# Message-passing edge loop: the per-edge destination and segment-cut rows are broadcast by the tensor engine instead of by DMA, with the PSUM banks of the loop reassigned

A Trainium2 kernel in raw Bass, reviewed for correctness before it was run.

## The reference

~~~python
import numpy as np
import jax
import jax.numpy as jnp
def _softmax(x, axis=-1):
    return jax.nn.softmax(x, axis=axis)
def _gelu(x):
    return jax.nn.gelu(x, approximate=True)
def _silu(x):
    return jax.nn.silu(x)
def _sigmoid(x):
    return jax.nn.sigmoid(x)
def _layernorm(x, axis=-1, eps=1e-05):
    m = jnp.mean(x, axis=axis, keepdims=True)
    v = jnp.var(x, axis=axis, keepdims=True)
    return (x - m) / jnp.sqrt(v + eps)
def _scatter_add(tgt, idx, src, axis=0):
    return tgt.at[idx].add(src)
def _segment_sum(src, seg, n):
    return jax.ops.segment_sum(src, seg, n)
kernel_name = 'mk_gnn_resnorm_d2_gnn_r8_02097e'
def setup_inputs(seed: int=0):
    np.random.seed(seed)
    _w = jnp.asarray
    def _rec_inputs():
        import jax
        import jax.numpy as jnp
        _gk = jax.random.key(seed)
        x = -0.000202 + 1 * jax.random.normal(jax.random.fold_in(_gk, 1), (12500, 128), jnp.float32)
        _s = jax.random.randint(jax.random.fold_in(_gk, 2), (100000,), 0, 12500, jnp.int32)
        _d = jax.random.randint(jax.random.fold_in(_gk, 3), (100000,), 0, 12500, jnp.int32)
        _loop = jnp.arange(12500, dtype=jnp.int32)
        src = jnp.concatenate([_s, _d, _loop])
        dst = jnp.concatenate([_d, _s, _loop])
        _o = jnp.argsort(dst, stable=True)
        src = src[_o]
        dst = dst[_o]
        edge_type_8 = jax.random.randint(jax.random.fold_in(_gk, 13), (212500,), 0, 8, jnp.int32)
        return (x, src, dst, edge_type_8)
    x, src, dst, edge_type_8 = _rec_inputs()
    def _L0_gnn_setup():
        import jax, jax.numpy as jnp
        import numpy as np
        N_NODES = 6250
        N_EDGES = 100000
        C_IN = 128
        HID = 128
        C_OUT = 128
        def _glorot(key, shape):
            fan_in, fan_out = shape
            lim = (6.0 / (fan_in + fan_out)) ** 0.5
            return jax.random.uniform(key, shape, jnp.float32, -lim, lim)
        def _edge_conv(x, src, dst, W1, b1, W2, b2, n_nodes):
            xi = x[dst]
            xj = x[src]
            m = jnp.concatenate([xi, xj - xi], axis=-1)
            h = jax.nn.relu(m @ W1 + b1) @ W2 + b2
            agg = jax.ops.segment_max(h, dst, num_segments=n_nodes)
            return jnp.where(jnp.isfinite(agg), agg, 0.0)
        key = jax.random.key(seed)
        ks = jax.random.split(key, 8)
        x = jax.random.normal(ks[0], (N_NODES, C_IN), jnp.float32)
        edge_index = jax.random.randint(ks[1], (2, N_EDGES), 0, N_NODES, jnp.int32)
        return {'x': x, 'edge_index': edge_index, 'W1_in': _glorot(ks[2], (2 * C_IN, HID)), 'b1_in': jnp.zeros((HID,), jnp.float32), 'W2_in': _glorot(ks[3], (HID, HID)), 'b2_in': jnp.zeros((HID,), jnp.float32), 'W1_hid': _glorot(ks[4], (2 * HID, HID)), 'b1_hid': jnp.zeros((HID,), jnp.float32), 'W2_hid': _glorot(ks[5], (HID, HID)), 'b2_hid': jnp.zeros((HID,), jnp.float32), 'W1_out': _glorot(ks[6], (2 * HID, HID)), 'b1_out': jnp.zeros((HID,), jnp.float32), 'W2_out': _glorot(ks[7], (HID, C_OUT)), 'b2_out': jnp.zeros((C_OUT,), jnp.float32)}
    _L0_gnn_all = _L0_gnn_setup()
    _L0_gnn_in = {k: v for k, v in _L0_gnn_all.items() if k in ('W1_in', 'b1_in', 'W2_in', 'b2_in', 'W1_hid', 'b1_hid', 'W2_hid', 'b2_hid', 'W1_out', 'b1_out', 'W2_out', 'b2_out')}
    del _L0_gnn_all
    def _L1_gnn_setup():
        import jax, jax.numpy as jnp
        import numpy as np
        N_NODES = 12500
        N_EDGES = 400000
        N_REL = 8
        EMB = 128
        key = jax.random.key(seed)
        k1, k2, k3, k4, k5 = jax.random.split(key, 5)
        node_emb = jax.random.normal(k1, (N_NODES, EMB), dtype=jnp.float32)
        weights = jax.random.normal(k2, (N_REL, EMB, EMB), dtype=jnp.float32)
        src = jax.random.randint(k3, (N_EDGES,), 0, N_NODES, dtype=jnp.int64 if jax.config.jax_enable_x64 else jnp.int32).astype(jnp.int64)
        rel = jax.random.randint(k4, (N_EDGES,), 0, N_REL).astype(jnp.int64)
        dst = jax.random.randint(k5, (N_EDGES,), 0, N_NODES).astype(jnp.int64)
        return {'node_emb': node_emb, 'weights': weights, 'src': src, 'rel': rel, 'dst': dst}
    _L1_gnn_all = _L1_gnn_setup()
    _L1_gnn_in = {k: v for k, v in _L1_gnn_all.items() if k in ('weights',)}
    del _L1_gnn_all
    return {'x': x, 'src': src, 'dst': dst, 'edge_type_8': edge_type_8, 'L0_gnn_W1_in': _L0_gnn_in['W1_in'], 'L0_gnn_b1_in': _L0_gnn_in['b1_in'], 'L0_gnn_W2_in': _L0_gnn_in['W2_in'], 'L0_gnn_b2_in': _L0_gnn_in['b2_in'], 'L0_gnn_W1_hid': _L0_gnn_in['W1_hid'], 'L0_gnn_b1_hid': _L0_gnn_in['b1_hid'], 'L0_gnn_W2_hid': _L0_gnn_in['W2_hid'], 'L0_gnn_b2_hid': _L0_gnn_in['b2_hid'], 'L0_gnn_W1_out': _L0_gnn_in['W1_out'], 'L0_gnn_b1_out': _L0_gnn_in['b1_out'], 'L0_gnn_W2_out': _L0_gnn_in['W2_out'], 'L0_gnn_b2_out': _L0_gnn_in['b2_out'], 'L1_gnn_weights': _L1_gnn_in['weights']}
def reference(x, src, dst, edge_type_8, L0_gnn_W1_in, L0_gnn_b1_in, L0_gnn_W2_in, L0_gnn_b2_in, L0_gnn_W1_hid, L0_gnn_b1_hid, L0_gnn_W2_hid, L0_gnn_b2_hid, L0_gnn_W1_out, L0_gnn_b1_out, L0_gnn_W2_out, L0_gnn_b2_out, L1_gnn_weights):
    import jax
    import jax.numpy as jnp
    def _L0_gnn_ref(x, edge_index, W1_in, b1_in, W2_in, b2_in, W1_hid, b1_hid, W2_hid, b2_hid, W1_out, b1_out, W2_out, b2_out):
        import jax, jax.numpy as jnp
        import numpy as np
        N_NODES = 6250
        N_EDGES = 100000
        C_IN = 128
        HID = 128
        C_OUT = 128
        def _glorot(key, shape):
            fan_in, fan_out = shape
            lim = (6.0 / (fan_in + fan_out)) ** 0.5
            return jax.random.uniform(key, shape, jnp.float32, -lim, lim)
        def _edge_conv(x, src, dst, W1, b1, W2, b2, n_nodes):
            xi = x[dst]
            xj = x[src]
            m = jnp.concatenate([xi, xj - xi], axis=-1)
            h = jax.nn.relu(m @ W1 + b1) @ W2 + b2
            agg = jax.ops.segment_max(h, dst, num_segments=n_nodes)
            return jnp.where(jnp.isfinite(agg), agg, 0.0)
        src, dst = (edge_index[0], edge_index[1])
        n = x.shape[0]
        x = _edge_conv(x, src, dst, W1_in, b1_in, W2_in, b2_in, n)
        x = jax.nn.relu(x)
        x = _edge_conv(x, src, dst, W1_hid, b1_hid, W2_hid, b2_hid, n)
        x = jax.nn.relu(x)
        x = _edge_conv(x, src, dst, W1_out, b1_out, W2_out, b2_out, n)
        return x
    def _L1_gnn_ref(node_emb, weights, src, rel, dst):
        import jax, jax.numpy as jnp
        import numpy as np
        N_NODES = 12500
        N_EDGES = 400000
        N_REL = 8
        EMB = 128
        n, e = node_emb.shape
        r = weights.shape[0]
        row = src + n * rel
        ones = jnp.ones(row.shape, dtype=node_emb.dtype)
        deg = jax.ops.segment_sum(ones, row, num_segments=r * n)
        inv = 1.0 / deg
        msg = node_emb[dst] * inv[row][:, None]
        agg = jax.ops.segment_sum(msg, row, num_segments=r * n)
        agg = agg.reshape(r, n, e)
        out = jnp.einsum('rij,rnj->ni', weights, agg)
        return jax.nn.relu(out)
    edge_index = jnp.stack([src, dst])
    x = _layernorm(x + _L0_gnn_ref(x, edge_index, L0_gnn_W1_in, L0_gnn_b1_in, L0_gnn_W2_in, L0_gnn_b2_in, L0_gnn_W1_hid, L0_gnn_b1_hid, L0_gnn_W2_hid, L0_gnn_b2_hid, L0_gnn_W1_out, L0_gnn_b1_out, L0_gnn_W2_out, L0_gnn_b2_out), axis=-1)
    x = _layernorm(x + _L1_gnn_ref(x, L1_gnn_weights, src, edge_type_8, dst), axis=-1)
    return x
_drawn_inputs = setup_inputs
def setup_inputs(seed=0):
    import zlib
    import numpy as np
    out = dict(_drawn_inputs(seed))
    spreads = {'L0_gnn_b1_in': (0.0, 0.1),
     'L0_gnn_b2_in': (0.0, 0.1),
     'L0_gnn_b1_hid': (0.0, 0.1),
     'L0_gnn_b2_hid': (0.0, 0.1),
     'L0_gnn_b1_out': (0.0, 0.1),
     'L0_gnn_b2_out': (0.0, 0.1)}
    factors = {}
    for name, (base, spread) in spreads.items():
        noise = np.random.default_rng([zlib.crc32(name.encode()), seed]).standard_normal(out[name].shape)
        drawn = base * np.exp(spread * noise) if base else spread * noise
        out[name] = jnp.asarray(drawn.astype(out[name].dtype))
    for name, factor in factors.items():
        out[name] = (out[name] * factor).astype(out[name].dtype)
    return out
~~~

## The kernel before

This version passed the check below.

Parts that the change does not touch are left out, as marked.

~~~python
from contextlib import ExitStack
import numpy as np
import concourse.bass as bass
from concourse import mybir
from concourse.alu_op_type import AluOpType as ALU
F32 = mybir.dt.float32
I32 = mybir.dt.int32
BF16 = mybir.dt.bfloat16
ACT = mybir.ActivationFunctionType
AX_X = mybir.AxisListType.X
PE_ENGINE = mybir.EngineType.PE
DVE_ENGINE = mybir.EngineType.DVE
P = 128
EPS = 1e-5
BIG = 3.3895313892515355e38
OUT_OF_BLOCK = 255
GT = 4
SL = 6
HG = 4
LG = 2 * HG
CB = 7
K = 3
WHY = "the block numbers are clamped to the table when they are made"
def gnn_kernel(nc, x, src, dst, etype, params, w_rel, out):
    N, C = x.shape
    E = dst.shape[0]
    R = w_rel.shape[0]
    assert C == P
    NB = -(-N // P)
    NT = -(-((E + NB * (P - 1)) // P) // (GT * LG)) * GT * LG
    NG = NT // GT
    NI = NG // SL
    REM = NG - NI * SL
    NL = NG // LG
    HT = HG * GT
    SENT = NT * P
    NQ = -(-NT // P)
    NTP = NQ * P
    ER = -(-(E + 1) // P)
    LC = -(-ER // P)
    ERP = P * LC
    NC = NB // CB
    NBT = NB + 1
    LAST = N - (NB - 1) * P
    NO_BLOCK = (NB + 2) * P
    TRASH = R * N
    W = P
    ZS = 2 * NL
    ZR = GT * 12 * -(-(TRASH + P) // (ZS * GT * 12))
    TR = ZR * ZS
    assert NB % CB == 0 and NB + 1 <= P and NB % 2 == 0 and NG % LG == 0
    ZP = 48
    assert ZR % ZP == 0
    TAIL = ERP * P + P - E
    dst_pad = nc.dram_tensor("dst_pad", (1 + E + TAIL,), I32).ap()
    src_pad = nc.dram_tensor("src_pad", (E + TAIL,), I32).ap()
    typ_pad = nc.dram_tensor("typ_pad", (E + TAIL,), I32).ap()
    row_dst = nc.dram_tensor("row_dst", (NTP, P), BF16).ap()
    row_cut = nc.dram_tensor("row_cut", (NTP, P), BF16).ap()
    row_key = nc.dram_tensor("row_key", (NTP, P), F32).ap()
    col_src = nc.dram_tensor("col_src", (P, NTP), I32).ap()
    col_end = nc.dram_tensor("col_end", (P, NTP), F32).ap()
    col_meta = nc.dram_tensor("col_meta", (P, NTP, 2), F32).ap()
    scan_rows = nc.dram_tensor("scan_rows", (NT * P + 1, P), F32).ap()
    blk_row = nc.dram_tensor("blk_row", (NQ, P), I32).ap()
    tab_b = nc.dram_tensor("tab_b", (NB * P, P), F32).ap()
    rel_tab = [nc.dram_tensor(f"rel_tab{k}", (TR, W), F32).ap() for k in range(K)]
    with ExitStack() as ctx:
        def sb(name, shape, dt=F32):
            return ctx.enter_context(nc.sbuf_tensor(name, shape, dt))
        def sem(name):
            return ctx.enter_context(nc.semaphore(name))
        ps = ctx.enter_context(nc.psum_tensor("ps", [P, 8, 512], F32))
        flat = ps[:, :, :].rearrange("p b c -> p (b c)")
        agg = sb("agg", [P, NBT * P])
        tab_a = sb("tab_a", [P, NBT * 3 * P], BF16)
        blocks = sb("blocks", [1, NTP], I32)
        ident = sb("ident", [P, P])
        iota = sb("iota", [P, P])
        below = sb("below", [P, P])
        pidx = sb("pidx", [P, 1])
        ones = sb("ones", [P, 1])
        ones_b = sb("ones_b", [P, 1], BF16)
        eps = sb("eps", [P, 1])
        zeros = sb("zeros", [P, ZR // ZP * W])
        trash_col = sb("trash_col", [P, 1])
        w1 = sb("w1", [P, 3, 2, P])
        w2 = sb("w2", [P, 3, P])
        wd = sb("wd", [P, 3, P])
        b1row = sb("b1row", [P, 3, P])
        b2col = sb("b2col", [P, 3])
        b2row = sb("b2row", [P, P])
        b2neg = sb("b2neg", [1, 3 * P])
        lane1 = sb("lane1", [P, 1], BF16)
        iota_b = sb("iota_b", [P, P], BF16)
        blk_col = sb("blk_col", [P, NQ])
        endrow = sb("endrow", [P, NB], I32)
        wr_t = sb("wr_t", [P, R, P])
        WORK = 10240
        work = sb("work", [P, WORK])
# ... lines 101 to 169 left out
        mv = [a.cut(CB * 2).rearrange("p (b s) -> p b s", s=2) for _ in range(2)]
        dev = [a.cut(CB) for _ in range(2)]
        inv_dev = [a.cut(CB) for _ in range(2)]
        off_dev = [a.cut(CB) for _ in range(2)]
        meta_o = [a.cut(P * 2) for _ in range(2)]
        end_o = [a.cut(P) for _ in range(2)]
        a = Area(agg, NBT * P)
        idx = [a.cut(HT, I32) for _ in range(2)]
        end_c = [a.cut(HT) for _ in range(2)]
        two = [a.cut(GT * 2 * P, BF16).rearrange("p (c e) -> p c e", c=2) for _ in range(LG)]
        rows = [a.cut(GT * P).rearrange("p (t f) -> p t f", f=P) for _ in range(LG)]
        hot_t = [a.cut(GT * P, BF16) for _ in range(2)]
        h1 = [a.cut(GT * P) for _ in range(2)]
        scan = [a.cut(GT * P) for _ in range(2)]
        h2e = [a.cut(GT * P) for _ in range(2)]
        ends = [a.cut(GT * P, BF16).rearrange("p (t n) -> p t n", n=P) for _ in range(2)]
        a = Area(work, WORK)
        a.at = 2 * CB * P
        end_at = a.cut(NTP)
        row_base = a.cut(NTP)
        row_t = a.cut(NTP)
        blk_hot = a.cut(NQ * NB).rearrange("p (q b) -> p q b", b=NB)
        no_edge = a.cut(NB)
# ... lines 193 to 242 left out
        s_mid = sem("s_mid")
        s_lo = sem("s_lo")
        s_neg = sem("s_neg")
        s_bf = sem("s_bf")
        s_bd = [sem(f"s_bd{k}") for k in range(2)]
        s_tv = sem("s_tv")
        s_idx = [sem(f"s_idx{k}") for k in range(2)]
        s_endc = [sem(f"s_endc{k}") for k in range(2)]
        s_two = [sem(f"s_two{k}") for k in range(LG)]
        s_rows = [sem(f"s_rows{k}") for k in range(LG)]
        s_st = [sem(f"s_st{k}") for k in range(2)]
        s_sent = sem("s_sent")
        s_found = sem("s_found")
        s_ecol = sem("s_ecol")
        s_base = sem("s_base")
        s_er = sem("s_er")
        s_et = sem("s_et")
        s_ec = sem("s_ec")
        s_g = [sem(f"s_g{k}") for k in range(2)]
        s_hot = sem("s_hot")
        s_p1 = sem("s_p1")
        s_h1 = sem("s_h1")
        s_p2 = sem("s_p2")
        s_scan = sem("s_scan")
        s_p3 = sem("s_p3")
        s_h2e = sem("s_h2e")
        s_ends = sem("s_ends")
        s_zero = sem("s_zero")
# ... lines 271 to 304 left out
        GP_PAD, GP_ALL = 3, 9
        SLOTS = LG
        PV_CONST = 14
        PV_FULL = PV_CONST + 2
        PV_WIN0 = PV_FULL + 2
        PV_START = PV_WIN0 + 4
        PV_TILES = PV_START + 4
        PV_PAST = PV_TILES + 4
        PV_BLK = PV_PAST + 6
        NW = 17
        WV = 4
        NVC = 4
        NVR = 4
        NVB = 1
        NVN = 2
# ... lines 320 to 327 left out
        class Lt:
            def __init__(self, l, i, k, d=0):
# ... lines 330 to 333 left out
                self.i = i + (k - d) // LG
                self.g = self.i * LG + self.k
                self.G = self.g + l * NG
                self.n = self.i + l * NL
                self.H = 2 * self.n + self.h
        def loop(eng, first, end):
            return nc.Fori(first, end, engines=[eng.engine], hint_back_edge=True)
        def after(eng, semaphore, value):
            if not (isinstance(value, int) and value <= 0):
                eng.wait_ge(semaphore, value)
        def blocked(ap):
            return ap.rearrange("p (b f) -> p b f", f=P)
        def part_view(c, h):
            return tab_a[:, bass.ds(c * (CB * 3 * P), CB * 3 * P)].rearrange(
                "p (b t f) -> p b t f", t=3, f=P)[:, :, h, :]
        def chunk_of(ap, c):
            return ap[:, bass.ds(c * CB * P, CB * P)]
        def uses(k):
            return GT * NG // K + (1 if k < GT * NG % K else 0)
        def ends_of(c):
            return [endrow[:, b:b + 1] for b in range(c * CB, (c + 1) * CB)]
        def body_groups(i):
            return [(i, k) for k in range(SL)]
        block = ctx.enter_context(nc.Block())
        @block.sync
        def _(sp):
            tick = lambda: sp.sem_inc(s_tick["sp"], 1)
# ... lines 361 to 365 left out
            sp.wait_ge(s_padd, 3 * 16)
            with nc.allow_non_contiguous_dma(reason="the last edge of each row of 128, once"):
                sp.dma_start(last_i, dst_pad[P:P + ERP * P].rearrange("(p c e) -> p c e", c=LC, e=P)[:, :, 0]
                             ).then_inc(s_last, 16)
# ... lines 370 to 385 left out
                sp.dma_start(blk_row.rearrange("q p -> p q"), blk_i).then_inc(s_blk, 16)
            sp.wait_ge(s_blk, 16)
            sp.dma_start(blocks[:, :], blk_row.rearrange("q p -> (q p)").rearrange("(a n) -> a n", a=1)
                         ).then_inc(s_blk, 16)
            with loop(sp, 0, NQ // 2) as i:
                sp.wait_ge(s_wo, i + 1)
                tick()
                for s in range(2):
                    q = 2 * i + s
                    sp.dma_start(row_dst[bass.ds(q * P, P), :], loc_b[s]).then_inc(s_store[s], 16)
                    sp.dma_start(row_cut[bass.ds(q * P, P), :], cut_b[s]).then_inc(s_store[s], 16)
                    sp.dma_start(row_key[bass.ds(q * P, P), :], key_f[s]).then_inc(s_store[s], 16)
                    sp.dma_start(col_meta[:, bass.ds(q * P, P), :].rearrange("p j f -> p (j f)"),
                                 meta_o[s]).then_inc(s_store[s], 16)
                    sp.dma_start(col_src[:, bass.ds(q * P, P)], src_o[s]).then_inc(s_store[s], 16)
                    sp.dma_start(col_end[:, bass.ds(q * P, P)], end_o[s]).then_inc(s_store[s], 16)
            def x_chunk(i, s, free, whole=True):
                c = 2 * i + s
                sp.wait_ge(free, c + 1)
                tick()
                if whole:
                    sp.dma_start(xin[s], x[bass.ds(c * CB * P, CB * P), :].rearrange("(b p) f -> p b f", p=P)
                                 ).then_inc(s_xin[s], 16)
                else:
                    c0 = (NC - 1) * CB * P
                    sp.dma_start(xin[s][:, 0:CB - 1, :],
# ... lines 412 to 420 left out
            for l in range(3):
                if l == 0:
# ... lines 423 to 432 left out
                    for s in range(2):
                        store_b(0, NC // 2 - 1, s)
                else:
                    with loop(sp, 0, NC // 2) as i:
                        for s in range(2):
                            store_b(l, i, s)
                sp.wait_ge(s_lo, NC * (l + 1) + 2)
                if l == 0:
                    for s in range(2):
                        sp.wait_ge(s_store[s], 96 * (NQ // 2))
                    sp.wait_ge(s_neg, 1)
                sp.dma_start(scan_rows[SENT:SENT + 1, :], b2neg[:, l * P:(l + 1) * P]).then_inc(s_sent, 16)
                def load_two(i, k):
                    at = Lt(l, i, k)
                    for c, of in enumerate((row_dst, row_cut)):
                        sp.dma_start(two[k][:, c, :], of[bass.ds(at.g * GT, GT), :].rearrange("t e -> (t e)")
                                     .partition_broadcast(P)).then_inc(s_two[k], 16)
                def store_body(i, following):
                    for k in range(LG):
                        at = Lt(l, i, k)
                        sp.wait_ge(s_h2e, at.G + 3)
                        tick()
                        sp.dma_start(scan_rows[bass.ds(at.g * GT * P, GT * P), :].rearrange("(p t) f -> p t f", t=GT),
                                     h2e[at.s].rearrange("p (t f) -> p t f", f=P)).then_inc(s_st[at.s], 16)
                        if following is not None:
                            load_two(following, k)
                if l == 0:
                    for k in range(LG):
                        load_two(0, k)
                with loop(sp, 0, NL - 1) as i:
                    store_body(i, i + 1)
                store_body(NL - 1, 0 if l < 2 else None)
            def root_x(i, s, whole=True):
                c = 2 * i + s
                sp.wait_ge(s_res, c + 1)
# ... lines 468 to 485 left out
            def load_keys(i, k):
                at = At(i, k)
                sp.wait_ge(s_rid, at.g + 1)
                tick()
                sp.dma_start(r_meta[k], col_meta[:, bass.ds(at.g * GT, GT), :]).then_inc(s_rl[k], 16)
                sp.dma_start(key_bc[k], row_key[bass.ds(at.g * GT, GT), :].rearrange("t e -> (t e)")
                             .partition_broadcast(P)).then_inc(s_rl[k], 16)
            with loop(sp, 0, NI) as i:
                for _, k in body_groups(i):
# ... lines 495 to 499 left out
            def load_parts(b, s):
                after(sp, s_add3, b - 1)
                tick()
                for k in range(K):
# ... lines 504 to 506 left out
                    else:
                        sp.dma_start(part[s][:, k, :], view[bass.ds(b * P, P), :]).then_inc(s_part[s], 16)
            def store_out(b, s):
                sp.wait_ge(s_fo, b + 1)
# ... lines 511 to 513 left out
                else:
                    sp.dma_start(out[bass.ds(b * P, P), :], y_out[s]).then_inc(s_out[s], 16)
            def last_step(b, s):
                if not isinstance(b, int) or b + 2 < NB:
# ... lines 518 to 532 left out
        def _(pool):
# ... lines 534 to 539 left out
            g.iota(iota[:, :], [[1, P]], base=0, channel_multiplier=0, **exact).then_inc(s_gp, 1)
            g.iota(pidx[:, :], [[0, 1]], base=0, channel_multiplier=1, **exact).then_inc(s_gp, 1)
            g.iota(thr_row, [[P, NBT]], base=0, channel_multiplier=0, **exact).then_inc(s_gp, 1)
            g.iota(thr_col, [[0, 1]], base=0, channel_multiplier=P, **exact).then_inc(s_gp, 1)
            g.iota(jbase, [[P * P, NQ]], base=0, channel_multiplier=P, **exact).then_inc(s_gp, 1)
            g.iota(iota_j, [[1, NTP]], base=0, channel_multiplier=0, **exact).then_inc(s_gp, 1)
            as_elements = lambda v: v.rearrange("(a n) -> a n", a=1)
            pool.wait_ge(s_padd, 3 * 16)
            pool.wait_ge(s_pv, PV_WIN0)
            g.indirect_dma_start(win_i, None, as_elements(dst_pad),
                                 bass.IndirectOffsetOnAxis(ap=win_at, axis=1)).then_inc(s_row0, 16)
            pool.wait_ge(s_pad, 4 * 16)
            with loop(pool, 0, NQ // 2) as i:
# ... lines 553 to 564 left out
            def gather_ends(l, c, s):
# ... lines 566 to 569 left out
                for b, rows_at in enumerate(ends_of(c)):
                    g.indirect_dma_start(xin[s][:, b, :], None, scan_rows,
                                         bass.IndirectOffsetOnAxis(ap=rows_at, axis=0)).then_inc(s_g[s], 16)
            pool.sem_inc(s_lo, 2)
            for l in range(3):
# ... lines 575 to 636 left out
        def _(pe):
# ... lines 638 to 642 left out
            pe.wait_ge(s_pv, PV_START)
            mm(ps[0:NB, 1, 0:1], step_mat[0:NBT, 0:NB], start, start=True, stop=True).then_inc(s_pt, 1)
            pe.wait_ge(s_pv, PV_TILES)
            mm(ps[0:NB, 2, 0:1], upto_mat[0:NB, 0:NB], nt_f, start=True, stop=True).then_inc(s_pt, 1)
            pe.wait_ge(s_pv, PV_PAST)
            for q in range(NQ):
# ... lines 649 to 660 left out
            def products(l, i, s, turn=None):
# ... lines 662 to 670 left out
                for b in range(CB):
                    last = mm(flat[:, 1024 + b * P:1024 + (b + 1) * P], xs[s][:, b * P:(b + 1) * P], w1[:, l, 1],
                              start=True, stop=True)
                last.then_inc(s_tb, 1)
            def turn_x(l, i, s, extra=0):
                if l == 0:
                    pe.wait_ge(s_xin[s], 16 * (i + 1) + extra)
                else:
                    pe.wait_ge(s_g[s], 16 * CB * ((l - 1) * (NC // 2) + i + 1))
                for b in range(CB):
                    last = tr(flat[:, 3072 + b * P:3072 + (b + 1) * P], xin[s][:, b, :], ident[:, :])
                last.then_inc(s_xt, 1)
            def step(l, i, k, lo=False, hi=False):
                live = lambda d: not ((lo and k < d) or (hi and k >= d))
                if live(0):
                    at = Lt(l, i, k)
                    _, blk = nc.values_load_multi_w_load_instructions(
                        blocks[0:1, bass.ds(at.g * GT, GT)], engines=[PE_ENGINE], min_val=0, max_val=NB,
                        skip_runtime_bounds_check_because=WHY)
                    pe.wait_ge(s_hot, at.G + 1)
                    pe.wait_ge(s_h1, at.G + 1)
                    pe.wait_ge(s_rows[at.k], 64 * (at.n + 1))
                    for t in range(GT):
                        to = ps[:, at.s, t * P:(t + 1) * P]
                        mm(to, rows[at.k][:, t, :], ident[:, :], is_transpose=True, start=True, stop=False)
                        for h in range(3):
                            last = mm(to, tab_a[:, bass.ds(blk[t] * (3 * P) + h * P, P)],
                                      hot_t[at.s][:, t * P:(t + 1) * P], start=False, stop=(h == 2))
                    last.then_inc(s_p1, 1)
                if live(1):
                    at = Lt(l, i, k, 1)
                    pe.wait_ge(s_h1, at.G + 3)
                    pe.wait_ge(s_scan, at.G + 1)
                    mm(ps[:, 2 + at.s, :], w2[:, l], h1[at.s], start=True, stop=True).then_inc(s_p2, 1)
                if l == 0 and live(1):
                    pe.wait_ge(s_ends, at.G + 3)
                    if at.j == 0:
                        pe.wait_ge(s_ecol, at.H + 1)
                    for t in range(GT):
                        last = mm(ps[:, 6 + at.h, at.j * GT + t:at.j * GT + t + 1], ends[at.s][:, t, :], lane1[:, :],
                                  start=True, stop=True)
                    last.then_inc(s_found, 1)
                if live(2):
                    at = Lt(l, i, k, 2)
                    pe.wait_ge(s_scan, at.G + 3)
                    pe.wait_ge(s_h2e, at.G + 1)
                    for t in range(GT):
                        last = tr(ps[:, 4 + at.s, t * P:(t + 1) * P], scan[at.s][:, t * P:(t + 1) * P], ident[:, :])
                    last.then_inc(s_p3, 1)
            def end_rows():
                pe.wait_ge(s_ec, 3)
                for q in range(NQ):
                    last = tr(flat[:, q * P:(q + 1) * P], end_at[:, q * P:(q + 1) * P], ident[:, :])
                last.then_inc(s_et, 1)
                pe.wait_ge(s_er, 3)
                for q in range(NQ):
                    last = mm(ps[:, 4, 0:NB], row_t[:, q * P:(q + 1) * P], blk_hot[:, q, :],
                              start=(q == 0), stop=(q == NQ - 1))
                last.then_inc(s_et, 1)
# ... lines 730 to 734 left out
            for l in range(3):
                turn_x(l, 0, 0)
                with loop(pe, 0, NC // 2 - 1) as i:
                    products(l, i, 0, turn=(l, i, 1))
                    products(l, i, 1, turn=(l, i + 1, 0))
                products(l, NC // 2 - 1, 0, turn=(l, NC // 2 - 1, 1, 16))
                products(l, NC // 2 - 1, 1)
                if l == 0:
                    pe.wait_ge(s_blk, 32)
                pe.wait_ge(s_lo, NC * (l + 1) + 2)
                for k in range(LG):
                    step(l, 0, k, lo=True)
                with loop(pe, 1, NL) as i:
                    for k in range(LG):
                        step(l, i, k)
                for k in range(2):
                    step(l, NL, k, hi=True)
                if l == 0:
                    end_rows()
            pe.wait_ge(s_lo, NC * 4 + 2)
            def rel_step(i, k, new=True, old=True):
                if new:
                    at = At(i, k)
                    pe.wait_ge(s_rh, at.g + 3)
                    pe.wait_ge(s_rs, at.g + 1)
                    for t in range(GT):
                        last = mm(ps[:, at.s, t * P:(t + 1) * P], hot_e[at.s][:, t, :], same[at.s][:, t, :],
                                  start=True, stop=True)
                    last.then_inc(s_ra, 1)
                if old:
# ... lines 765 to 812 left out
        def _(act):
            tick = lambda: act.sem_inc(s_tick["act"], 1)
            a_ = nc.scalar.activation
            def copy_chunk(l, i, s):
# ... lines 817 to 820 left out
                if l == 0:
                    a_(xs[s], flat[:, 3072:3072 + CB * P], ACT.Copy).then_inc(s_xs, 1)
                else:
                    a_(xs[s], flat[:, 3072:3072 + CB * P], ACT.Relu, bias=b2col[:, l - 1:l]).then_inc(s_xc, 1)
            def b_chunk(l, i, s):
                cc = l * NC + 2 * i + s
                act.wait_ge(s_tb, cc + 3)
                after(act, s_bd[s], 16 * (l * (NC // 2) + i))
                tick()
                a_(bout[s], flat[:, 1024:1024 + CB * P], ACT.Copy).then_inc(s_bf, 1)
            def high_part(l, i, s):
                c = 2 * i + s
                act.wait_ge(s_af, l * NC + c + 2)
                tick()
                of = afull[s] if l < 3 else chunk_of(agg, c)
                a_(part_view(c, 0), blocked(of), ACT.Copy).then_inc(s_hi, 1)
            def mid_part(l, i, s):
                c = 2 * i + s
                act.wait_ge(s_re, l * NC + c + 1)
                tick()
                a_(part_view(c, 1), blocked(afull[s]), ACT.Copy).then_inc(s_mid, 1)
            def root_chunk(i, s):
                act.wait_ge(s_y, 2 * i + s + 1)
                tick()
                a_(dev[s], mv[s][:, :, 1], ACT.Sqrt, bias=eps[:, :]).then_inc(s_dev, 1)
            def scale_chunk(i, s):
                c = 2 * i + s
# ... lines 848 to 852 left out
                last.then_inc(s_af, 1)
            def chunk_step(l, i, s, first=False, last=False):
                before = (i, 0) if s == 1 else (i - 1, 1)
                if not first and l < 3:
# ... lines 857 to 866 left out
            def chunks(l):
# ... lines 868 to 878 left out
                mid_part(l, NC // 2 - 1, 1)
            def load_idx(l, i, h, ends=False):
                act.dma_start(idx[h], col_src[:, bass.ds((i * 2 + h) * HT, HT)]).then_inc(s_idx[h], 16)
                if ends:
                    act.dma_start(end_c[h], col_end[:, bass.ds((i * 2 + h) * HT, HT)]).then_inc(s_endc[h], 16)
            def step(l, i, k, lo=False, hi=False, following=None, wrap=False):
                live = lambda d: not ((lo and k < d) or (hi and k >= d))
                if live(0):
                    at = Lt(l, i, k)
                    act.wait_ge(s_p1, at.G + 1 + SLOTS)
                    act.wait_ge(s_p2, at.G + 1)
                    a_(h1[at.s], ps[:, at.s, :], ACT.Relu).then_inc(s_h1, 1)
                    if at.j == HG - 1 and following is not None:
                        if l == 0:
                            act.wait_ge(s_ends, at.G + 3)
                            tick()
                        load_idx(l, following, at.h, ends=l == 0 and not wrap)
                if live(2):
                    at = Lt(l, i, k, 2)
                    act.wait_ge(s_p3, at.G + 3)
                    after(act, s_st[at.s], 16 * (HG * at.n + at.k // 2))
                    a_(h2e[at.s], ps[:, 4 + at.s, :], ACT.Copy).then_inc(s_h2e, 1)
            def clear(l, i, h):
                z = 2 * i + h
                act.dma_start(rel_tab[l][bass.ds(z * ZR, ZR), :].rearrange("(p r) w -> p (r w)", p=ZP),
                              zeros[0:ZP, :]).then_inc(s_ztab, 16)
            for q in (s_h1, s_h2e):
                act.sem_inc(q, 2)
            act.sem_inc(s_bf, 1)
            for l in range(3):
                if l == 0:
                    act.wait_ge(s_pv, PV_CONST)
                    act.wait_ge(s_w, NW * 16)
                chunks(l)
                act.wait_ge(s_lo, NC * (l + 1) + 2)
                for s in range(2):
                    act.wait_ge(s_bd[s], 8 * NC * (l + 1))
                if l == 0:
                    for s in range(2):
                        act.wait_ge(s_store[s], 96 * (NQ // 2))
                    for h in range(2):
                        load_idx(0, 0, h, ends=True)
                for k in range(LG):
                    step(l, 0, k, lo=True, following=1)
# ... lines 923 to 935 left out
                if l == 0:
                    act.wait_ge(s_et, 1)
                    a_(row_t, flat[:, 0:NTP], ACT.Copy).then_inc(s_er, 3)
            chunks(3)
            for q in (s_rs, s_rm):
                act.sem_inc(q, 2)
            act.wait_ge(s_lo, NC * 4 + 2)
            def rel_step(i, k, new=True, old=True):
                if new:
                    at = At(i, k)
                    act.wait_ge(s_ra, at.g + 3)
                    act.wait_ge(s_rb, at.g + 1)
                    a_(spread[at.s], ps[:, at.s, :], ACT.Copy).then_inc(s_rs, 1)
                if old:
                    at = At(i, k, 1)
# ... lines 951 to 953 left out
                    act.wait_ge(s_rb, at.g + 3)
                    a_(msg[at.k], ps[:, 2 + at.s, :].rearrange("p (t f) -> p t f", f=P), ACT.Copy).then_inc(s_rm, 1)
            for k in range(SL):
                rel_step(0, k, old=k > 0)
# ... lines 958 to 966 left out
            def turned(b, s):
                act.wait_ge(s_ft, b + 3)
                act.wait_ge(s_fm, b + 1)
                a_(mean_t[s], flat[:, s * 1024:(s + 1) * 1024], ACT.Copy).then_inc(s_fa, 1)
            def means(b, s):
                act.wait_ge(s_tot, b + 3)
# ... lines 973 to 978 left out
            def root(b, s):
                act.wait_ge(s_fy, b + 3)
                a_(o_dev[s], o_mv[s][:, 1:2], ACT.Sqrt, bias=eps[:, :]).then_inc(s_fd, 1)
            def last_step(b, s):
                if not isinstance(b, int) or b >= 2:
# ... lines 984 to 998 left out
        def _(dve):
# ... lines 1000 to 1063 left out
            def windows(i):
                for s in range(2):
                    last = v.tensor_copy(win_from[s], from_i[:, bass.ds(2 * i + s, 1)])
                last.then_inc(s_from, 1)
            def edge_pair(i, last=False):
                n = [0]
                def stage(*parts):
# ... lines 1071 to 1073 left out
                    n[0] += 1
                    end.then_inc(s_wv, 1)
                    dve.wait_ge(s_wv, i * WV + n[0])
                    tick()
# ... lines 1078 to 1111 left out
                for s in range(2):
                    v.tensor_copy(src_o[s], ps[:, 6 + s, 0:P])
                    v.tensor_copy(end_o[s], ps[:, 6 + s, P:2 * P])
                    end = v.tensor_copy(meta_o[s].rearrange("p (j f) -> p f j", f=2),
                                        ps[:, 6 + s, 2 * P:4 * P].rearrange("p (f j) -> p f j", f=2))
                end.then_inc(s_wo, 1)
                assert n[0] == WV
            windows(0)
# ... lines 1120 to 1123 left out
            for s in range(2):
                dve.wait_ge(s_store[s], 96 * (NQ // 2))
            dve.wait_ge(s_blk, 32)
            for q in (s_scan, s_ends, s_ecol):
# ... lines 1128 to 1137 left out
            def remainder(l, i, s):
# ... lines 1139 to 1143 left out
                of = afull[s] if l < 3 else chunk_of(agg, c)
                v.tensor_tensor(blocked(afull[s]), blocked(of), part_view(c, 0), ALU.subtract).then_inc(s_re, 1)
            def low_part(l, i, s):
                c = 2 * i + s
                dve.wait_ge(s_mid, l * NC + c + 1)
                tick()
                v.tensor_tensor(part_view(c, 2), blocked(afull[s]), part_view(c, 1), ALU.subtract
                                ).then_inc(s_lo, 1)
            def table_step(l, i, s, last=False):
                cc = l * NC + 2 * i + s
                dve.wait_ge(s_ta, cc + 1)
                dve.wait_ge(s_lo, cc + 1)
                tick()
                v.tensor_tensor(blocked(afull[s]), blocked(flat[:, 0:CB * P]),
                                b1row[:, l:l + 1, :].to_broadcast([P, CB, P]), ALU.add).then_inc(s_af, 1)
                if l > 0 and not last:
                    guard(l, *((i, 1) if s == 0 else (i + 1, 0)))
                remainder(l, i, s)
                if l > 0 and not (isinstance(cc, int) and cc == l * NC):
                    low_part(l, *((i, 0) if s == 1 else (i - 1, 1)))
            def step(l, i, k, lo=False, hi=False):
                live = lambda d: not ((lo and k < d) or (hi and k >= d))
                if live(0):
                    at = Lt(l, i, k)
                    dve.wait_ge(s_two[at.k], 32 * (at.n + 1))
                    dve.wait_ge(s_p1, at.G - 1 + SLOTS)
                    v.tensor_scalar(hot_t[at.s], two[at.k][:, 0, :], pidx[:, 0:1], None, ALU.is_equal).then_inc(s_hot, 1)
                    if l == 0:
                        if at.j == 0:
                            dve.wait_ge(s_endc[at.h], 16 * (at.n + 1))
                        dve.wait_ge(s_found, at.G + 1)
                        for t in range(GT):
                            col = at.j * GT + t
                            last = v.tensor_scalar(ends[at.s][:, t, :], iota_b[:, :], end_c[at.h][:, col:col + 1], None,
                                                   ALU.is_equal)
                        last.then_inc(s_ends, 1)
                if live(2):
                    at = Lt(l, i, k, 2)
                    dve.wait_ge(s_p2, at.G + 3)
                    dve.wait_ge(s_p3, at.G + 1)
                    dve.wait_ge(s_scan, at.G + 2)
                    v.tensor_tensor_scan(scan[at.s], two[at.k][:, 1, :], ps[:, 2 + at.s, :],
                                         scan[1 - at.s][:, GT * P - 1:GT * P], ALU.min, ALU.max).then_inc(s_scan, 1)
                    if l == 0 and at.j == HG - 1:
                        dve.wait_ge(s_found, at.G + 3)
                        tick()
                        v.tensor_copy(end_at[:, bass.ds((at.i * 2 + at.h) * HT, HT)], ps[:, 6 + at.h, 0:HT]
                                      ).then_inc(s_ecol, 1)
            def end_rows():
                dve.wait_ge(s_base, 1)
                dve.wait_ge(s_ecol, 2 * NL + 2)
                for q in range(NQ):
                    last = v.tensor_scalar(blk_hot[:, q, :], iota[:, 0:NB], blk_col[:, q:q + 1], None, ALU.is_equal)
                last.then_inc(s_ec, 1)
                v.scalar_tensor_tensor(out=row_base, in0=end_at, scalar=0.0, in1=row_base, op0=ALU.is_gt, op1=ALU.mult
                                       ).then_inc(s_ec, 1)
                dve.wait_ge(s_ec, 2)
                v.scalar_tensor_tensor(out=end_at, in0=end_at, scalar=float(GT), in1=row_base, op0=ALU.mult, op1=ALU.add
                                       ).then_inc(s_ec, 1)
                dve.wait_ge(s_et, 2)
                v.tensor_scalar(no_edge, ps[:, 4, 0:NB], 0.0, float(SENT + 1), ALU.is_equal, ALU.mult
                                ).then_inc(s_ec, 1)
                dve.wait_ge(s_ec, 4)
                v.scalar_tensor_tensor(out=endrow[:, :], in0=ps[:, 4, 0:NB], scalar=-1.0, in1=no_edge, op0=ALU.add,
                                       op1=ALU.add).then_inc(s_er, 3)
            for l in range(3):
# ... lines 1210 to 1220 left out
                if l == 0:
                    dve.wait_ge(s_lo, NC + 2)
                    dve.wait_ge(s_tb, NC + 2)
                    for s in range(2):
                        dve.wait_ge(s_bd[s], 8 * NC)
                    v.memset(end_at, 0.0).then_inc(s_zero, 1)
                dve.wait_ge(s_p3, NG * l + 2)
                v.memset(scan[1][:, GT * P - 1:GT * P], 0.0).then_inc(s_zero, 1)
                dve.wait_ge(s_zero, l + 2)
                for k in range(LG):
# ... lines 1231 to 1238 left out
            dve.sem_inc(s_res, 2)
            def norm_chunk(i, s, first=False, last=False):
                c = 2 * i + s
                dve.wait_ge(s_g[s], 16 * CB * (2 * (NC // 2) + i + 1))
# ... lines 1243 to 1252 left out
                ch(v.copy_predicated(got, bad, zeros[:, 0:CB * P]))
                dve.wait_ge(s_xin[s], 16 * (NC // 2 + i + 1 + (1 if s == 1 else 0) * (1 if last else 0) + (1 if s == 1 else 0)))
                tick()
                v.tensor_tensor(resid[s], got, xs[s], ALU.add).then_inc(s_res, 1)
# ... lines 1257 to 1261 left out
                for b in range(CB):
                    end = v.bn_aggr(mv[s][:, b, :], st6[:, b, :])
                end.then_inc(s_y, 1)
                before = (i, 0) if s == 1 else (i - 1, 1)
                if not first:
# ... lines 1267 to 1291 left out
            dve.sem_inc(s_rid, SL)
            def rel_group(i, k, lo):
                at = At(i, k)
                m = [0]
# ... lines 1296 to 1388 left out
_LAYERS = ("in", "hid", "out")
_INS = ["x", "src", "dst", "edge_type_8"] + [
    f"L0_gnn_{p}_{l}" for l in _LAYERS for p in ("W1", "b1", "W2", "b2")] + ["L1_gnn_weights"]
def kernel(**inputs):
# ... lines 1393 to 1398 left out
    for name in _INS:
        a = _np.ascontiguousarray(inputs[name])
        arrays[f"in_{name}"] = a
        aps[name] = nc.dram_tensor(f"in_{name}", a.shape, _mybir.dt.from_np(a.dtype), kind="ExternalInput").ap()
    n, c = inputs["x"].shape
    out = nc.dram_tensor("out_0", (n, c), _mybir.dt.float32, kind="ExternalOutput").ap()
# ... lines 1405 to 1409 left out
~~~

## The change

Each group of four edge tiles needs its local destinations and its scan cuts on all 128 partitions. Instead of two partition-broadcast DMAs per group, the new code stores both in one DRAM tensor `row_two`, loads a single row onto partition 0 or 32, and spreads it with a one-row matmul against ones. Destinations land in bank 6, where VectorE compares them directly. Cuts land in bank 7, and ScalarE copies them to `cut_s` in bf16 for the scan. To free those banks, layer 0 turns its scan results through bank 4 alone and collects segment ends in bank 5.

~~~diff
--- before.py
+++ after.py
@@ -54,10 +54,9 @@
     TAIL = ERP * P + P - E
     dst_pad = nc.dram_tensor("dst_pad", (1 + E + TAIL,), I32).ap()
     src_pad = nc.dram_tensor("src_pad", (E + TAIL,), I32).ap()
     typ_pad = nc.dram_tensor("typ_pad", (E + TAIL,), I32).ap()
-    row_dst = nc.dram_tensor("row_dst", (NTP, P), BF16).ap()
-    row_cut = nc.dram_tensor("row_cut", (NTP, P), BF16).ap()
+    row_two = nc.dram_tensor("row_two", (NTP, 2, P), BF16).ap()
     row_key = nc.dram_tensor("row_key", (NTP, P), F32).ap()
     col_src = nc.dram_tensor("col_src", (P, NTP), I32).ap()
     col_end = nc.dram_tensor("col_end", (P, NTP), F32).ap()
     col_meta = nc.dram_tensor("col_meta", (P, NTP, 2), F32).ap()
@@ -79,9 +78,9 @@
         iota = sb("iota", [P, P])
         below = sb("below", [P, P])
         pidx = sb("pidx", [P, 1])
         ones = sb("ones", [P, 1])
-        ones_b = sb("ones_b", [P, 1], BF16)
+        ones_b = sb("ones_b", [33, P], BF16)
         eps = sb("eps", [P, 1])
         zeros = sb("zeros", [P, ZR // ZP * W])
         trash_col = sb("trash_col", [P, 1])
         w1 = sb("w1", [P, 3, 2, P])
@@ -175,9 +174,11 @@
         end_o = [a.cut(P) for _ in range(2)]
         a = Area(agg, NBT * P)
         idx = [a.cut(HT, I32) for _ in range(2)]
         end_c = [a.cut(HT) for _ in range(2)]
-        two = [a.cut(GT * 2 * P, BF16).rearrange("p (c e) -> p c e", c=2) for _ in range(LG)]
+        twos = a.cut(LG // 2 * GT * 2 * P, BF16, 33).rearrange("p (k t c e) -> p k t c e", t=GT, c=2, e=P)
+        two = [twos[32 * (k % 2):32 * (k % 2) + 1, k // 2] for k in range(LG)]
+        cut_s = [a.cut(GT * P, BF16) for _ in range(2)]
         rows = [a.cut(GT * P).rearrange("p (t f) -> p t f", f=P) for _ in range(LG)]
         hot_t = [a.cut(GT * P, BF16) for _ in range(2)]
         h1 = [a.cut(GT * P) for _ in range(2)]
         scan = [a.cut(GT * P) for _ in range(2)]
@@ -248,8 +249,11 @@
         s_tv = sem("s_tv")
         s_idx = [sem(f"s_idx{k}") for k in range(2)]
         s_endc = [sem(f"s_endc{k}") for k in range(2)]
         s_two = [sem(f"s_two{k}") for k in range(LG)]
+        s_dstb = sem("s_dstb")
+        s_cutb = sem("s_cutb")
+        s_cuts = sem("s_cuts")
         s_rows = [sem(f"s_rows{k}") for k in range(LG)]
         s_st = [sem(f"s_st{k}") for k in range(2)]
         s_sent = sem("s_sent")
         s_found = sem("s_found")
@@ -347,8 +351,12 @@
             return tab_a[:, bass.ds(c * (CB * 3 * P), CB * 3 * P)].rearrange(
                 "p (b t f) -> p b t f", t=3, f=P)[:, :, h, :]
         def chunk_of(ap, c):
             return ap[:, bass.ds(c * CB * P, CB * P)]
+        def turn_one(l):
+            return 1 if l == 0 else 0
+        def turn_bank(l, at):
+            return 4 if l == 0 else 4 + at.s
         def uses(k):
             return GT * NG // K + (1 if k < GT * NG % K else 0)
         def ends_of(c):
             return [endrow[:, b:b + 1] for b in range(c * CB, (c + 1) * CB)]
@@ -391,10 +399,10 @@
                 sp.wait_ge(s_wo, i + 1)
                 tick()
                 for s in range(2):
                     q = 2 * i + s
-                    sp.dma_start(row_dst[bass.ds(q * P, P), :], loc_b[s]).then_inc(s_store[s], 16)
-                    sp.dma_start(row_cut[bass.ds(q * P, P), :], cut_b[s]).then_inc(s_store[s], 16)
+                    sp.dma_start(row_two[bass.ds(q * P, P), 0, :], loc_b[s]).then_inc(s_store[s], 16)
+                    sp.dma_start(row_two[bass.ds(q * P, P), 1, :], cut_b[s]).then_inc(s_store[s], 16)
                     sp.dma_start(row_key[bass.ds(q * P, P), :], key_f[s]).then_inc(s_store[s], 16)
                     sp.dma_start(col_meta[:, bass.ds(q * P, P), :].rearrange("p j f -> p (j f)"),
                                  meta_o[s]).then_inc(s_store[s], 16)
                     sp.dma_start(col_src[:, bass.ds(q * P, P)], src_o[s]).then_inc(s_store[s], 16)
@@ -443,11 +451,10 @@
                     sp.wait_ge(s_neg, 1)
                 sp.dma_start(scan_rows[SENT:SENT + 1, :], b2neg[:, l * P:(l + 1) * P]).then_inc(s_sent, 16)
                 def load_two(i, k):
                     at = Lt(l, i, k)
-                    for c, of in enumerate((row_dst, row_cut)):
-                        sp.dma_start(two[k][:, c, :], of[bass.ds(at.g * GT, GT), :].rearrange("t e -> (t e)")
-                                     .partition_broadcast(P)).then_inc(s_two[k], 16)
+                    sp.dma_start(two[k], row_two[bass.ds(at.g * GT, GT), :, :].rearrange("(a t) c e -> a t c e", a=1)
+                                 ).then_inc(s_two[k], 16)
                 def store_body(i, following):
                     for k in range(LG):
                         at = Lt(l, i, k)
                         sp.wait_ge(s_h2e, at.G + 3)
@@ -679,9 +686,16 @@
                     pe.wait_ge(s_g[s], 16 * CB * ((l - 1) * (NC // 2) + i + 1))
                 for b in range(CB):
                     last = tr(flat[:, 3072 + b * P:3072 + (b + 1) * P], xin[s][:, b, :], ident[:, :])
                 last.then_inc(s_xt, 1)
-            def step(l, i, k, lo=False, hi=False):
+            def ones_of(k):
+                return ones_b[32 * (k % 2):32 * (k % 2) + 1, :]
+            def spread_dst(l, i, k):
+                at = Lt(l, i, k)
+                pe.wait_ge(s_two[at.k], 16 * (at.n + 1))
+                after(pe, s_hot, at.G)
+                mm(ps[:, 6, :], ones_of(at.k), two[at.k][:, :, 0, :], start=True, stop=True).then_inc(s_dstb, 1)
+            def step(l, i, k, lo=False, hi=False, end=False):
                 live = lambda d: not ((lo and k < d) or (hi and k >= d))
                 if live(0):
                     at = Lt(l, i, k)
                     _, blk = nc.values_load_multi_w_load_instructions(
@@ -696,27 +710,32 @@
                         for h in range(3):
                             last = mm(to, tab_a[:, bass.ds(blk[t] * (3 * P) + h * P, P)],
                                       hot_t[at.s][:, t * P:(t + 1) * P], start=False, stop=(h == 2))
                     last.then_inc(s_p1, 1)
+                    if not end:
+                        following = Lt(l, i, k, -1)
+                        spread_dst(l, following.i, following.k)
                 if live(1):
                     at = Lt(l, i, k, 1)
                     pe.wait_ge(s_h1, at.G + 3)
                     pe.wait_ge(s_scan, at.G + 1)
                     mm(ps[:, 2 + at.s, :], w2[:, l], h1[at.s], start=True, stop=True).then_inc(s_p2, 1)
+                    pe.wait_ge(s_cuts, at.G + 2)
+                    mm(ps[:, 7, :], ones_of(at.k), two[at.k][:, :, 1, :], start=True, stop=True).then_inc(s_cutb, 1)
                 if l == 0 and live(1):
                     pe.wait_ge(s_ends, at.G + 3)
                     if at.j == 0:
                         pe.wait_ge(s_ecol, at.H + 1)
                     for t in range(GT):
-                        last = mm(ps[:, 6 + at.h, at.j * GT + t:at.j * GT + t + 1], ends[at.s][:, t, :], lane1[:, :],
-                                  start=True, stop=True)
+                        col = at.h * HT + at.j * GT + t
+                        last = mm(ps[:, 5, col:col + 1], ends[at.s][:, t, :], lane1[:, :], start=True, stop=True)
                     last.then_inc(s_found, 1)
                 if live(2):
                     at = Lt(l, i, k, 2)
                     pe.wait_ge(s_scan, at.G + 3)
-                    pe.wait_ge(s_h2e, at.G + 1)
+                    pe.wait_ge(s_h2e, at.G + 1 + turn_one(l))
                     for t in range(GT):
-                        last = tr(ps[:, 4 + at.s, t * P:(t + 1) * P], scan[at.s][:, t * P:(t + 1) * P], ident[:, :])
+                        last = tr(ps[:, turn_bank(l, at), t * P:(t + 1) * P], scan[at.s][:, t * P:(t + 1) * P], ident[:, :])
                     last.then_inc(s_p3, 1)
             def end_rows():
                 pe.wait_ge(s_ec, 3)
                 for q in range(NQ):
@@ -741,13 +760,16 @@
                 products(l, NC // 2 - 1, 1)
                 if l == 0:
                     pe.wait_ge(s_blk, 32)
                 pe.wait_ge(s_lo, NC * (l + 1) + 2)
+                spread_dst(l, 0, 0)
                 for k in range(LG):
                     step(l, 0, k, lo=True)
-                with loop(pe, 1, NL) as i:
+                with loop(pe, 1, NL - 1) as i:
                     for k in range(LG):
                         step(l, i, k)
+                for k in range(LG):
+                    step(l, NL - 1, k, end=k == LG - 1)
                 for k in range(2):
                     step(l, NL, k, hi=True)
                 if l == 0:
                     end_rows()
@@ -892,18 +914,23 @@
                         if l == 0:
                             act.wait_ge(s_ends, at.G + 3)
                             tick()
                         load_idx(l, following, at.h, ends=l == 0 and not wrap)
+                if live(1):
+                    at = Lt(l, i, k, 1)
+                    act.wait_ge(s_cutb, at.G + 1)
+                    act.wait_ge(s_scan, at.G + 1)
+                    a_(cut_s[at.s], ps[:, 7, :], ACT.Copy).then_inc(s_cuts, 1)
                 if live(2):
                     at = Lt(l, i, k, 2)
                     act.wait_ge(s_p3, at.G + 3)
                     after(act, s_st[at.s], 16 * (HG * at.n + at.k // 2))
-                    a_(h2e[at.s], ps[:, 4 + at.s, :], ACT.Copy).then_inc(s_h2e, 1)
+                    a_(h2e[at.s], ps[:, turn_bank(l, at), :], ACT.Copy).then_inc(s_h2e, 1)
             def clear(l, i, h):
                 z = 2 * i + h
                 act.dma_start(rel_tab[l][bass.ds(z * ZR, ZR), :].rearrange("(p r) w -> p (r w)", p=ZP),
                               zeros[0:ZP, :]).then_inc(s_ztab, 16)
-            for q in (s_h1, s_h2e):
+            for q in (s_h1, s_h2e, s_cuts):
                 act.sem_inc(q, 2)
             act.sem_inc(s_bf, 1)
             for l in range(3):
                 if l == 0:
@@ -1164,11 +1191,11 @@
             def step(l, i, k, lo=False, hi=False):
                 live = lambda d: not ((lo and k < d) or (hi and k >= d))
                 if live(0):
                     at = Lt(l, i, k)
-                    dve.wait_ge(s_two[at.k], 32 * (at.n + 1))
+                    dve.wait_ge(s_dstb, at.G + 1)
                     dve.wait_ge(s_p1, at.G - 1 + SLOTS)
-                    v.tensor_scalar(hot_t[at.s], two[at.k][:, 0, :], pidx[:, 0:1], None, ALU.is_equal).then_inc(s_hot, 1)
+                    v.tensor_scalar(hot_t[at.s], ps[:, 6, :], pidx[:, 0:1], None, ALU.is_equal).then_inc(s_hot, 1)
                     if l == 0:
                         if at.j == 0:
                             dve.wait_ge(s_endc[at.h], 16 * (at.n + 1))
                         dve.wait_ge(s_found, at.G + 1)
@@ -1181,14 +1208,15 @@
                     at = Lt(l, i, k, 2)
                     dve.wait_ge(s_p2, at.G + 3)
                     dve.wait_ge(s_p3, at.G + 1)
                     dve.wait_ge(s_scan, at.G + 2)
-                    v.tensor_tensor_scan(scan[at.s], two[at.k][:, 1, :], ps[:, 2 + at.s, :],
+                    dve.wait_ge(s_cuts, at.G + 3)
+                    v.tensor_tensor_scan(scan[at.s], cut_s[at.s], ps[:, 2 + at.s, :],
                                          scan[1 - at.s][:, GT * P - 1:GT * P], ALU.min, ALU.max).then_inc(s_scan, 1)
                     if l == 0 and at.j == HG - 1:
                         dve.wait_ge(s_found, at.G + 3)
                         tick()
-                        v.tensor_copy(end_at[:, bass.ds((at.i * 2 + at.h) * HT, HT)], ps[:, 6 + at.h, 0:HT]
+                        v.tensor_copy(end_at[:, bass.ds((at.i * 2 + at.h) * HT, HT)], ps[:, 5, at.h * HT:(at.h + 1) * HT]
                                       ).then_inc(s_ecol, 1)
             def end_rows():
                 dve.wait_ge(s_base, 1)
                 dve.wait_ge(s_ecol, 2 * NL + 2)
~~~

## The check

The check is the build for the chip, then a run in the instruction-level simulator with its race detector on. The run must end, and the outputs must be finite and agree with the reference within bounds. The ways it can end:

A. it passes
B. a data race: two accesses to the same memory (SBUF, PSUM or DRAM) that nothing orders, a PSUM bank conflict among them
C. a semaphore race: a wait that different increments can meet, or an increment or clear that is not ordered with a wait and can change what the wait sees
D. deadlock or hang: instructions wait on each other for ever, whether the build finds the cycle, the simulator stops, or the run times out
E. NaN or inf turns up in an output or on the way
F. wrong values: finite, but they differ from the reference by more than the check allows
G. a read of memory that was never written or still holds another tile's data, or an access out of bounds
H. the build refuses the kernel: no space, an operand or instruction that the hardware rules do not allow, or a check of the builder such as low-precision accumulation
I. the chip stops the program with an error

## The review, before the run

**Sizes.** E = 212500 gives NT = 1760, NG = 440, NL = 55, HT = 16. The `agg` area now needs 64 + 2048 + 512 + 4096 + 512 + 3·1024 + 512 = 10816 of 12672 words. Keeping all eight rows on one partition would have needed 12864, which explains partitions 0 and 32.

**`row_two` and `two`.** There are still six stores per q, so `96 * (NQ // 2)` holds. One DMA per load matches `16 * (at.n + 1)`. A reload follows `s_h2e >= G+3`. That implies p3, scan, `cut_s` and the cut matmul of the same group, so both PE reads are over. Safe.

**Bank 6.** `after(pe, s_hot, at.G)` means hot(G-1) has read the bank. VectorE waits `s_dstb >= G+1`. The spreads are one before the loop, then one per step except the last: 440 per layer. Safe.

**Bank 7 and `cut_s`.** `s_cuts` starts at 2. PE waits G+2 (copy G-1 done), ScalarE waits `s_cutb >= G+1`, and VectorE waits `s_cuts >= G+3`. ScalarE's `s_scan >= G+1` means scan(G-2) has released that half of `cut_s`. Safe.

**Bank 4 in layer 0.** `at.G + 1 + turn_one(l)` becomes G+2, so h2e(G-1) has been read. Between layers, the stores and gathers order the change to two banks. Safe.

**Bank 5 in layer 0.** This place deserves the least trust. The halves used to occupy banks `6 + at.h`; now both sit in bank 5 at columns `at.h * HT`. The wait was not changed: `if at.j == 0: pe.wait_ge(s_ecol, at.H + 1)`. With its offset of 2, it guards the copy two halves back, the one with the same columns.

Take G' as the last group of half H.
- VectorE copies `ps[:, 5, at.h * HT:(at.h + 1) * HT]` in its step G'+2, after scan(G') and after `s_found >= G'+3`.
- PE writes found(G'+1), the first columns of half H+1, in its own step G'+2. It has by then waited for hot(G'+2), ends(G'+1), scan(G'-1), cut_s(G') and `s_ecol >= H+2`. That last value covers copies only through H-1.
- None of these orders the write after copy(H), and copy(H) waits only for found(G').

PE can therefore write bank 5 while VectorE reads bank 5 on the same partitions. The columns differ, but the Trainium skill's PSUM page says different columns of one bank and quadrant still collide and that software must guard by bank. The next write, found(G'+2), is ordered by hot(G'+3). The gap is exactly one write per half, about 109 times in layer 0. Waiting for `H + 2` at `j == 0` would close it.

**Deadlock.** In step G, PE needs hot(G), h1(G-1), cut_s(G-2), ends(G-1) and scan(G-2). Each follows from PE work already issued in steps up to G. No cycle was found, and the tail steps cover the last group on all three engines.

**Numerics and reads.** A contraction over one row reproduces bf16 values exactly, including 255 and BIG, which is the largest finite bf16. All 16 columns of a half are written before the copy. `ones_b` is presumably set among the initial constants, before PE's `PV_START` wait.

**Build.** Lines not shown leave three things open: whether `cut` takes a third argument, whether `ones_b` has another user, and whether matmul accepts a `[1, 4, 128]` moving operand against a `[128, 512]` output. PE also gains eight unrolled register loads per layer. Each looks likely to be fine.

If races are tracked only by overlapping bytes, bank 5 passes. If they are tracked by bank, it does not.

Chances: A 28, B 56, C 2, D 3, E 1, F 2, G 1, H 6, I 1.

Forecast: B

## The result

The version failed with a data race.

~~~text
PsumBankConflict: PSUM bank conflict (core 0): PE WRITE(ps) and the earlier DVE READ(ps) both use PSUM bank 5, partitions 0-31, and nothing orders them: the earlier instruction is DVE instruction #385 and engine PE is only synchronized with DVE instructions through #379. Two engines may not access one 2048-byte PSUM bank within the same 32-partition quadrant at the same time, reads included and whether or not their bytes overlap (here partitions 0-127 on DVE and 0-127 on PE): the bank is one single-ported RAM per partition and the hardware does not arbitrate. On trn2 the NEFF runs to completion and NRT reports TRAINIUM_NC_ERROR_TYPE_PSUM_COLLISION (NRT_EXEC_COMPLETED_WITH_ERR, code 1004), a colliding read can return corrupted data and a colliding Activation or DVE write is mostly dropped; measured for every pairing of a PE write, an Activation read or write and a DVE read or write in one block, clean across quadrants and across banks. Order the two with a semaphore wait, or put them on different banks. (neuron-cc's scheduler fences such pairs, in a pass concourse does not run; Tile serializes the accesses to each PSUM bank.)
Prior Instruction I-16482 : DVE TensorCopy out=[dt.float32@work_set+1792:[[10240, 128], [1, 16]]] in=[dt.float32@ps_set+2560:[[4096, 128], [1, 16]]]  update:S[s_ecol]++1
Current Instruction I-4082 :  PE Matmult wait:S[s_ecol]>=2 out=[dt.float32@ps_set+2576:[[4096, 128], [1, 1]]] in=[dt.bfloat16@lane1_set:[[1, 128], [1, 1]], dt.bfloat16@agg_set+20608:[[25344, 128], [1, 128]]] start_tensor_calc=True stop_tensor_calc=True tile_size=(128, 128) tile_position=(0, 0) 
~~~

## The repair

A later version passed the same check. Against the failing version:

~~~diff
--- before.py
+++ after.py
@@ -718,19 +718,19 @@
                     at = Lt(l, i, k, 1)
                     pe.wait_ge(s_h1, at.G + 3)
                     pe.wait_ge(s_scan, at.G + 1)
                     mm(ps[:, 2 + at.s, :], w2[:, l], h1[at.s], start=True, stop=True).then_inc(s_p2, 1)
                     pe.wait_ge(s_cuts, at.G + 2)
                     mm(ps[:, 7, :], ones_of(at.k), two[at.k][:, :, 1, :], start=True, stop=True).then_inc(s_cutb, 1)
                 if l == 0 and live(1):
                     pe.wait_ge(s_ends, at.G + 3)
                     if at.j == 0:
-                        pe.wait_ge(s_ecol, at.H + 1)
+                        pe.wait_ge(s_ecol, at.H + 2)
                     for t in range(GT):
                         col = at.h * HT + at.j * GT + t
                         last = mm(ps[:, 5, col:col + 1], ends[at.s][:, t, :], lane1[:, :], start=True, stop=True)
                     last.then_inc(s_found, 1)
                 if live(2):
                     at = Lt(l, i, k, 2)
                     pe.wait_ge(s_scan, at.G + 3)
                     pe.wait_ge(s_h2e, at.G + 1 + turn_one(l))
                     for t in range(GT):
~~~

## Why

**The fault.** The collection of segment ends in layer 0 moved from two banks to one, but the wait that protects it stayed as it was. Before the change, PE wrote `ps[:, 6 + at.h, ...]`, so neighbouring halves of four groups used banks 6 and 7 in turn. The new lines are `col = at.h * HT + at.j * GT + t` with `ps[:, 5, col:col + 1]` on PE, and `ps[:, 5, at.h * HT:(at.h + 1) * HT]` in the VectorE copy. Both halves now live in bank 5, 16 columns each.

The unchanged line is `pe.wait_ge(s_ecol, at.H + 1)`. `s_ecol` gains one per copied half, and its final wait is `2 * NL + 2` for 2·NL = 110 halves, which points to a starting value of 2. The line that would set it is among those left out. With that start, H + 1 means H - 1 copies are done, the last being copy H - 2. That is the right distance with two banks and one half too short with one.

**The message, worked out.**
- PE waits `S[s_ecol]>=2`, so H = 1. Its output is `ps_set+2576`: 2576 = 5·512 + 16, which is bank 5, column 16, the first column of half 1. This is group 4, which PE handles as `live(1)` in the steps before its loop (i = 0), k = 5.
- The VectorE read starts at `ps_set+2560`, bank 5 column 0, and covers 16 columns. It writes `work_set+1792`; 1792 = 2·CB·P is the start of `end_at`. So it is the copy of half 0, made after the scan of group 3 in VectorE's step k = 5.
- With that starting value the wait holds nothing back.
- PE's newest knowledge of VectorE at that point is hot(5), from `pe.wait_ge(s_hot, at.G + 1)` in its step k = 5. In VectorE's order hot(5) is followed by four `ends` instructions, the scan and the copy, six places on. This fits "through #379" against #385. Which instruction #379 is was inferred from that count; the tool does not name it.

The bytes are disjoint. The conflict is over the bank.

**The repair.** It changes one line: `at.H + 1` becomes `at.H + 2`. For H = 1 the wait is now for 3, which only the copy of half 0 can supply. In general PE's first write of a half follows the copy of the half before. Later writes of the half follow on PE's queue. The reverse direction was already ordered by `dve.wait_ge(s_found, at.G + 3)`.

This cures the fault: the two accesses are really ordered, and nothing is hidden from the check. It adds no cycle. Copy 0, in VectorE's step 5, needs found(3) and p2(3), both issued in PE's step 4, cut_s(3), and p3(1) from step 3. The passing run agrees. No other line changed, so the rest of the rework (bank 4 for the turned scan, banks 6 and 7, `two`, `cut_s`) passes as first written.

**Not settled.** The tool message shows one conflict, so the 108 later transitions between halves in layer 0 are shown only by the same arithmetic.

## On a chip

It could do harm on a chip. By the Trainium skill's PSUM page, a TensorE write and a VectorE read in one bank and quadrant at the same time raise `PSUM_COLLISION` even at disjoint columns, the run ends with status 1004, and the read can return wrong data, here the segment ends in `end_at`. Whether the two instructions would really meet in time in this kernel was not run.

## The review in hindsight

The review was right in cause, letter and remedy. The deciding step was to take `pe.wait_ge(s_ecol, at.H + 1)`, subtract the starting value of 2, and see that it covers the copy two halves back while the new layout needs the copy one half back. It then listed what else PE had waited for (hot(G'+2), ends(G'+1), scan(G'-1), cut_s(G')) and showed that none follows copy(H). With G' = 3 that is the pair the tool reported, and `H + 2` is the repair that passed.

Two small flaws remain. The gap is called "exactly one write per half", but found(G'+1) is four one-column matmuls. The closing line leaves open that races might be tracked "only by overlapping bytes", though letter B of the check names a PSUM bank conflict, and the PSUM page it had just used makes the bank and quadrant the unit of conflict.

## What to carry to other kernels

When two buffers that alternated between PSUM banks are merged into one bank, recompute every wait that guarded their reuse: a distance of two becomes a distance of one, even where the columns are disjoint. Subtract the semaphore's starting value and name the last event that the wait really covers. Then check each engine pair per bank and quadrant, since an unchanged wait line can become wrong when only the operands beside it move.
